# A change to a kernel

A Trainium2 kernel in Tile for eight cores. Each change is traced through the code before it is run; then its result is given, and at the end why.

## The inputs

From the reference program:

~~~python
kernel_name = 'mk_decoder_postln_d1_seqx_r8_0d24fe'
~~~

The reference program's inputs, by name, type and shape, before any split over the cores:

~~~text
x: bfloat16 [16, 100, 128]
ctx_1024: bfloat16 [16, 1444, 128]
L0_attn_Wh: bfloat16 [128, 128]
L0_attn_bh: bfloat16 [128]
L0_attn_Wq: bfloat16 [128, 128]
L0_attn_bq: bfloat16 [128]
L0_attn_Wk: bfloat16 [128, 128]
L0_attn_bk: bfloat16 [128]
L0_attn_Wv: bfloat16 [128, 128]
L0_attn_bv: bfloat16 [128]
L0_attn_beta: bfloat16 [128]
L0_attn_ln_w: bfloat16 [128]
L0_attn_ln_b: bfloat16 [128]
L0_attn_Wo: bfloat16 [128, 128]
L0_attn_bo: bfloat16 [128]
L0_xattn_qln_g: bfloat16 [128]
L0_xattn_qln_b: bfloat16 [128]
L0_xattn_kvln_g: bfloat16 [128]
L0_xattn_kvln_b: bfloat16 [128]
L0_xattn_Wq: bfloat16 [128, 128]
L0_xattn_Wk: bfloat16 [128, 128]
L0_xattn_Wv: bfloat16 [128, 128]
L0_xattn_Wg: bfloat16 [128, 128]
L0_xattn_bg: bfloat16 [128]
L0_xattn_Wo: bfloat16 [128, 128]
L0_ffn_Wr: bfloat16 [128, 8]
L0_ffn_Wg: bfloat16 [8, 128, 512]
L0_ffn_Wu: bfloat16 [8, 128, 512]
L0_ffn_Wd: bfloat16 [8, 512, 128]
~~~

## The kernel

This version passes the check below.

~~~python
import math
import numpy as np
import ml_dtypes
import concourse.tile as tile
from concourse import bass, mybir
N_CORES = 8
NB = 2
NQ = 100
C = 128
NH = 16
KEYS = 1444
NT = 11
REM = KEYS - NT * 128
NE = 8
HID = 512
EPS = 1e-5
NEG = -3e38
HALF = 8 * NQ
DEPTH_SCALE = 1.0 / math.sqrt(12)
F32 = mybir.dt.float32
BF16 = mybir.dt.bfloat16
ALU = mybir.AluOpType
ACT = mybir.ActivationFunctionType
I32 = mybir.dt.int32
DEN_LO, DEN_HI = 1e-25, 1e30
C_ID = 0
C_M144 = 128
C_HM = C_M144 + 144
C_END = C_HM + 4
def _consts():
    a = np.zeros((128, C_END), np.float32)
    a[:, C_ID:C_ID + 128] = np.eye(128)
    j = np.arange(128)
    a[:, C_M144:C_M144 + 128] = (j[:, None] % NH) == (j[None, :] % NH)
    a[:, C_M144 + 128:C_M144 + 144] = (j[:, None] % NH) == np.arange(NH)[None, :]
    for i in range(4):
        a[:, C_HM + i] = ((j % 32) // 8) == i
    return a.astype(ml_dtypes.bfloat16)
def input_shard_spec():
    ax = ("core_a", "core_b", "hbm")
    return {"x": (ax, None, None), "ctx_1024": (ax, None, None)}
def kernel(tc, ins, outs):
    nc = tc.nc
    x, ctx, out = ins["x"], ins["ctx_1024"], outs[0]
    V, S, G, T = nc.vector, nc.scalar, nc.gpsimd, nc.tensor
    consts_d = nc.inline_tensor(_consts())
    from contextlib import ExitStack
    with ExitStack() as es:
        cp = es.enter_context(tc.sbuf_pool(name="cp", bufs=1))
        wk = es.enter_context(tc.sbuf_pool(name="wk", bufs=2))
        pp = es.enter_context(tc.sbuf_pool(name="pp", bufs=4))
        ps = es.enter_context(tc.psum_pool(name="ps", bufs=2))
        def row(name):
            return ins[name][:].unsqueeze(0)
        def col(name):
            return ins[name][:].unsqueeze(1)
        xs = cp.tile([NQ, NB, C], BF16, name="xs")
        nc.sync.dma_start(out=xs[:], in_=x[:, :, :].rearrange("b n c -> n b c"))
        cst = cp.tile([128, C_END], BF16, name="cst")
        S.dma_start(out=cst[:], in_=consts_d[:])
        ident = cst[:, C_ID:C_ID + 128]
        m144 = cst[:, C_M144:C_M144 + 144]
        hmask = cst[:, C_HM:C_HM + 4]
        brow = cp.tile([1, 7, 128], BF16, name="brow")
        BK, BQ, BV, BH, BETA, BO, BG = range(7)
        for i, nm in ((BK, "attn_bk"), (BV, "attn_bv"), (BQ, "attn_bq"), (BH, "attn_bh"), (BETA, "attn_beta")):
            G.dma_start(out=brow[:, i, :], in_=row("L0_" + nm))
        wkvh = cp.tile([128, 3, 128], BF16, name="wkvh")
        wq = cp.tile([128, 128], BF16, name="wq")
        xw = cp.tile([128, 5, 128], BF16, name="xw")
        XQ, XK, XV, XG, XO = range(5)
        cx = cp.tile([128, 23, C], BF16, name="cx")
        wo = cp.tile([128, 128], BF16, name="wo")
        lnw_b = cp.tile([NQ, 128], BF16, name="lnw_b")
        lnb_b = cp.tile([NQ, 128], BF16, name="lnb_b")
        lncol = cp.tile([128, 4], BF16, name="lncol")
        def load_ctx(b, t0, n, eng):
            s0 = 12 * b + t0
            eng.dma_start(out=cx[:, s0:s0 + n, :],
                          in_=ctx[b, 128 * t0:128 * (t0 + n), :].rearrange("(p t) d -> p t d", t=n))
        V.memset(cx[:, 11, :], 0.0)
        nc.sync.dma_start(out=wkvh[:, 0, :], in_=ins["L0_attn_Wk"][:, :])
        nc.sync.dma_start(out=wkvh[:, 1, :], in_=ins["L0_attn_Wv"][:, :])
        nc.sync.dma_start(out=wq[:], in_=ins["L0_attn_Wq"][:, :])
        load_ctx(0, 0, 4, nc.sync)
        nc.sync.dma_start(out=wkvh[:, 2, :], in_=ins["L0_attn_Wh"][:, :])
        nc.sync.dma_start(out=lnw_b[:], in_=ins["L0_attn_ln_w"][:].partition_broadcast(NQ))
        nc.sync.dma_start(out=lnb_b[:], in_=ins["L0_attn_ln_b"][:].partition_broadcast(NQ))
        nc.sync.dma_start(out=xw[:, XK, :], in_=ins["L0_xattn_Wk"][:, :])
        nc.sync.dma_start(out=wo[:], in_=ins["L0_attn_Wo"][:, :])
        nc.sync.dma_start(out=xw[:, XQ, :], in_=ins["L0_xattn_Wq"][:, :])
        nc.sync.dma_start(out=xw[:, XV, :], in_=ins["L0_xattn_Wv"][:, :])
        G.dma_start(out=brow[:, BO, :], in_=row("L0_attn_bo"))
        for i, nm in enumerate(["kvln_g", "kvln_b", "qln_g", "qln_b"]):
            G.dma_start(out=lncol[:, i:i + 1], in_=col("L0_xattn_" + nm))
        G.dma_start(out=brow[:, BG, :], in_=row("L0_xattn_bg"))
        load_ctx(0, 4, 7, nc.sync)
        nc.sync.dma_start(out=xw[:, XG, :], in_=ins["L0_xattn_Wg"][:, :])
        nc.sync.dma_start(out=xw[:, XO, :], in_=ins["L0_xattn_Wo"][:, :])
        nc.sync.dma_start(out=cx[0:REM, 11, :], in_=ctx[0, 128 * NT:KEYS, :])
        nc.sync.dma_start(out=cx[64:64 + REM, 11, :], in_=ctx[1, 128 * NT:KEYS, :])
        load_ctx(1, 0, 11, nc.sync)
        wr = cp.tile([128, NE], BF16, name="wr")
        nc.sync.dma_start(out=wr[:], in_=ins["L0_ffn_Wr"][:, :])
        wg = cp.tile([128, NE, HID], BF16, name="wg")
        wu = cp.tile([128, NE, HID], BF16, name="wu")
        wd = cp.tile([128, NE, HID], BF16, name="wd")
        for h in range(2):
            e = slice(4 * h, 4 * h + 4)
            nc.sync.dma_start(out=wg[:, e, :], in_=ins["L0_ffn_Wg"][e].rearrange("e c h -> c e h"))
            nc.sync.dma_start(out=wu[:, e, :], in_=ins["L0_ffn_Wu"][e].rearrange("e c h -> c e h"))
            nc.sync.dma_start(out=wd[:, e, :].rearrange("p e (t c) -> p e t c", t=4),
                              in_=ins["L0_ffn_Wd"][e].rearrange("e (p t) c -> p e t c", t=4))
        ones = cp.tile([1, 2 * NQ], BF16, name="ones")
        V.memset(ones[:], 1.0)
        vo = cp.tile([NQ, NB, 144], BF16, name="vo")
        V.memset(vo[:, :, 128:144], 1.0)
        tw = cp.tile([1, 4], F32, name="tw")
        S.activation(tw[:, 0:1], ones[:, 0:1], ACT.Sigmoid)
        vext = cp.tile([128, 24, NH, 9], BF16, name="vext")
        V.memset(vext[:, 0:11, :, 8], 1.0)
        V.memset(vext[:, 12:23, :, 8], 1.0)
        for s_, k0 in ((11, 0), (23, 64)):
            G.memset(vext[:, s_, :, :], 0.0)
            G.memset(vext[k0:k0 + REM, s_, :, 8], 1.0)
        xhT = cp.tile([128, 23, 128], BF16, name="xhT")
        neghalf = cp.tile([128, 4], F32, name="neghalf")
        V.memset(neghalf[:], -0.5)
        epsc = cp.tile([128, 2], F32, name="epsc")
        V.memset(epsc[:, 0:1], EPS)
        V.memset(epsc[:, 1:2], EPS * EPS / (1.0 + EPS))
        Pb = [cp.tile([128, HALF + 28], BF16, name="P%d" % i) for i in range(4)]
        for i in range(4):
            G.memset(Pb[i][:, HALF:HALF + 28], 0.0)
        def psm(nm="mm", shape=(128, 512), dt=F32):
            return ps.tile(list(shape), dt, name=nm, tag="mm", bufs=2)
        def psp(nm="pp", shape=(128, 512), dt=F32):
            return ps.tile(list(shape), dt, name=nm, tag="pp", bufs=1)
        def pss():
            return ps.tile([128, 2, 512], F32, name="ss", tag="ss")
        def bn(src, nm):
            st = wk.tile([NQ, 6], F32, name="st" + nm)
            mv = wk.tile([NQ, 2], F32, name="mv" + nm)
            V.bn_stats(st[:], src)
            V.bn_aggr(mv[:], st[:])
            return mv
        def rsqrt(dst, var, eps):
            p, n = var.shape[0], var.shape[1]
            ve = wk.tile([128, 4], F32, name="ve")
            G.tensor_scalar_add(ve[0:p, 0:n], var, eps)
            G.tensor_tensor(out=dst, in0=ve[0:p, 0:n], in1=neghalf[0:p, 0:n], op=ALU.pow)
        xT = cp.tile([128, NB, NQ], BF16, name="xT")
        ks = cp.tile([NQ, NB, 128], BF16, name="ks")
        qT = cp.tile([128, NB, NQ], BF16, name="qT")
        hw = cp.tile([NQ, NB, 128], F32, name="hw")
        hb = cp.tile([NQ, NB, 128], F32, name="hb")
        hmf = cp.tile([128, 4], F32, name="hmf")
        wkm = cp.tile([128, 4, 128], BF16, name="wkm")
        A = cp.tile([128, 4, 512], BF16, name="A")
        wT = cp.tile([128, 3, 128], BF16, name="wT")
        lnf = cp.tile([128, 4], F32, name="lnf")
        Us = [[cp.tile([128, 400], BF16, name="U%d%d" % (b, g)) for g in range(4)] for b in range(NB)]
        x1s = [cp.tile([NQ, 128], F32, name="x1_%d" % b) for b in range(NB)]
        gates = [cp.tile([NQ, 128], F32, name="gate%d" % b) for b in range(NB)]
        x2s = [cp.tile([NQ, 128], F32, name="x2_%d" % b) for b in range(NB)]
        x2bs = [cp.tile([NQ, 128], BF16, name="x2b_%d" % b) for b in range(NB)]
        x2Ts = [cp.tile([128, NQ], BF16, name="x2T_%d" % b) for b in range(NB)]
        xcs = [cp.tile([128, NE, NQ], BF16, name="xc_%d" % b) for b in range(NB)]
        cws = [cp.tile([NQ, NE], F32, name="cw_%d" % b) for b in range(NB)]
        D = {}
        def phase_a(b):
            xb = xs[:, b, :]
            p2 = psm()
            T.matmul(p2[:, 0:144], lhsT=ks[:, b, :], rhs=vo[:, b, :], start=True, stop=True)
            M = wk.tile([128, 144], BF16, name="M")
            V.tensor_mul(M[:], p2[:, 0:144], m144)
            yield "kv"
            p3 = psm()
            T.matmul(p3[0:NQ, 0:144], lhsT=qT[:, b, :], rhs=M[:], start=True, stop=True)
            yield "num"
            r = wk.tile([NQ, 16], F32, name="rden")
            V.reciprocal(r[:], p3[0:NQ, 128:144])
            at = wk.tile([NQ, 128], F32, name="at")
            V.tensor_mul(at[:].rearrange("p (m h) -> p m h", h=NH),
                         p3[0:NQ, 0:128].rearrange("p (m h) -> p m h", h=NH),
                         r[:].unsqueeze(1).to_broadcast([NQ, 8, NH]))
            mv = bn(at[:], "a")
            rs = wk.tile([NQ, 1], F32, name="rsa")
            rsqrt(rs[:], mv[:, 1:2], EPS)
            yield "stat"
            if b:
                yield
            V.scalar_tensor_tensor(at[:], in0=at[:], scalar=mv[:, 0:1], in1=hw[:, b, :],
                                   op0=ALU.subtract, op1=ALU.mult)
            yield "stt"
            gt = wk.tile([NQ, 128], BF16, name="gt")
            V.scalar_tensor_tensor(gt[:], in0=at[:], scalar=rs[:], in1=hb[:, b, :], op0=ALU.mult, op1=ALU.add)
            yield "gt"
            p4 = psm()
            T.matmul(p4[0:NQ, 0:128], lhsT=ones[:, 0:NQ], rhs=brow[:, BO, :], start=True, stop=False)
            pg = psm("gTp", (128, NQ), BF16)
            T.transpose(pg[:], gt[:], ident[0:NQ, 0:NQ])
            yield "T"
            gT = wk.tile([128, NQ], BF16, name="gT")
            V.tensor_copy(gT[:], pg[:])
            yield "gT"
            T.matmul(p4[0:NQ, 0:128], lhsT=gT[:], rhs=wo[:], start=False, stop=True)
            yield "wo"
            y = wk.tile([NQ, 128], F32, name="ya")
            V.scalar_tensor_tensor(y[:], in0=p4[0:NQ, 0:128], scalar=0.0, in1=xb, op0=ALU.max, op1=ALU.add)
            yield from phase_a2(b, y)
        def phase_a2(b, y):
            mv = bn(y[:], "b")
            r2 = wk.tile([NQ, 2], F32, name="r2")
            rsqrt(r2[:, 0:1], mv[:, 1:2], EPS * EPS / (1.0 + EPS))
            yield "stat2"
            if b:
                yield
            z = wk.tile([NQ, 128], BF16, name="z")
            V.tensor_scalar(z[:], y[:], mv[:, 0:1], r2[:, 0:1], op0=ALU.subtract, op1=ALU.mult)
            yield "z"
            pz = psm("zTp", (128, NQ), BF16)
            T.transpose(pz[:], z[:], ident[0:NQ, 0:NQ])
            yield "zT"
            qn = wk.tile([128, NQ], BF16, name="qn")
            V.tensor_scalar(qn[:], pz[:], lnf[:, 2:3], lnf[:, 3:4], op0=ALU.mult, op1=ALU.add)
            D["a", b] = (y, mv, r2, qn)
            yield "qn"
        def make_u(b):
            qn = D["a", b][3]
            ups = []
            for g in range(4):
                up = psm()[:] if g < 2 or b else pss()[:, 0, :] if g == 2 else psp()[:]
                for i in range(4):
                    T.matmul(up[:, NQ * i:NQ * i + NQ], lhsT=A[:, g, 128 * i:128 * i + 128], rhs=qn[:],
                             start=True, stop=True)
                    if b and (4 * g + i) % 3 == 2 and i < 3:
                        yield
                if b == 0 and g % 2 == 0:
                    S.copy(out=Us[b][g][:], in_=up[:, 0:400])
                else:
                    V.tensor_copy(Us[b][g][:], up[:, 0:400])
                if b == 0 or g == 2:
                    yield
        def phase_b(b):
            y, mv, r2, qn = D["a", b]
            p6 = psm()
            T.matmul(p6[0:NQ, 0:128], lhsT=ones[:, 0:NQ], rhs=brow[:, BG, :], start=True, stop=False)
            T.matmul(p6[0:NQ, 0:128], lhsT=qn[:], rhs=wT[:, 1, :], start=False, stop=True)
            yield
            S.activation(gates[b][:], p6[0:NQ, 0:128], ACT.Tanh, scale=0.5)
            for _ in range(5):
                yield
            rsqrt(r2[:, 1:2], mv[:, 1:2], EPS)
            G.tensor_scalar(x1s[b][:], y[:], mv[:, 0:1], r2[:, 1:2], op0=ALU.subtract, op1=ALU.mult)
            G.tensor_scalar(gates[b][:], gates[b][:], 1.0, 0.5, op0=ALU.add, op1=ALU.mult)
            yield
        groups = {0: (0, 2), 6: (2, 2), 1: (4, 4), 2: (8, 4), 3: (12, 4), 4: (16, 4), 5: (20, 3)}
        def pbn(gi, t):
            t0, n = groups[gi]
            if t == 0:
                D["p", gi] = (wk.tile([128, 4, 6], F32, name="cst6"), wk.tile([128, 4, 2], F32, name="cmv", bufs=3),
                              wk.tile([128, 4], F32, name="crs", bufs=3))
            if t < n:
                V.bn_stats(D["p", gi][0][:, t, :], cx[:, t0 + t, :])
        def paggr(gi):
            t0, n = groups[gi]
            st, mv, rs = D["p", gi]
            for t in range(n):
                V.bn_aggr(mv[:, t, :], st[:, t, :])
            rsqrt(rs[:, 0:n], mv[:, 0:n, 1], EPS)
        def pnorm(gi, ts, eng):
            t0, n = groups[gi]
            st, mv, rs = D["p", gi]
            if ("xh", gi) not in D:
                D["xh", gi] = wk.tile([128, 4, 128], BF16, name="xh")
            xh = D["xh", gi]
            for t in ts:
                if t < n:
                    eng.tensor_scalar(xh[:, t, :], cx[:, t0 + t, :], mv[:, t, 0:1], rs[:, t:t + 1],
                                      op0=ALU.subtract, op1=ALU.mult)
        def ptrans(gi):
            t0, n = groups[gi]
            pt = psp("xhTp", (128, 4, 128), BF16)
            for t in range(n):
                T.transpose(pt[:, t, :], D["xh", gi][:, t, :], ident)
                if t == n - 1:
                    V.tensor_scalar(xhT[:, t0:t0 + n, :], pt[:, 0:n, :], lnf[:, 0:1], lnf[:, 1:2],
                                    op0=ALU.mult, op1=ALU.add)
                    if gi == 2:
                        V.memset(xhT[:, 11, REM:64], 0.0)
                        V.memset(xhT[:, 11, 64 + REM:128], 0.0)
                yield
        def vproj(gi):
            t0, n = groups[gi]
            pv = psp()
            for t in range(n):
                T.matmul(pv[:, 128 * t:128 * t + 128], lhsT=xhT[:, t0 + t, :], rhs=wT[:, 0, :], start=True, stop=True)
                if t < n - 1:
                    yield
            m = 3 if gi == 2 else n
            V.tensor_copy(vext[:, t0:t0 + m, :, 0:8],
                          pv[:, 0:128 * m].rearrange("p (t h e) -> p t h e", h=NH, e=8))
            if gi == 2:
                for s_, k0 in ((11, 0), (23, 64)):
                    V.tensor_copy(vext[k0:k0 + REM, s_, :, 0:8],
                                  pv[k0:k0 + REM, 384:512].rearrange("p (h e) -> p h e", e=8))
            yield
        SC = 1.0 / math.sqrt(8.0)
        def score(k, slot, half, parts):
            P = Pb[k % 4]
            sp = pss()
            for g2 in range(2):
                for (b, k0, kn) in parts:
                    T.matmul(sp[k0:k0 + kn, g2, 0:400], lhsT=xhT[:, slot, k0:k0 + kn],
                             rhs=Us[b][2 * half + g2][:], start=True, stop=True, tile_position=(0, k0))
            S.activation(P[:, 0:HALF].rearrange("p (g c) -> p g c", g=2), sp[:, :, 0:400], ACT.Exp, scale=SC)
        def apply(k, slot, half, parts):
            P = Pb[k % 4]
            for (b, k0, kn) in parts:
                vs = 23 if k0 else slot
                for h in range(8):
                    hh = 8 * half + h
                    T.matmul(acc[:, b, 9 * hh:9 * hh + 9], lhsT=P[:, NQ * h:NQ * h + 128],
                             rhs=vext[:, vs, hh, :], start=(k == 0 and h == 0),
                             stop=(slot == (11 if b == 0 else 22)), skip_group_check=True)
        def layernorm(y, dsts):
            mv = bn(y, "c")
            rs = wk.tile([NQ, 1], F32, name="rsc")
            rsqrt(rs[:], mv[:, 1:2], EPS)
            yield 2
            for d in dsts:
                V.tensor_scalar(d, y, mv[:, 0:1], rs[:], op0=ALU.subtract, op1=ALU.mult)
        def psa(nm="ch", shape=(128, 512), dt=F32):
            return ps.tile(list(shape), dt, name=nm, tag="acc", bufs=1)
        acs = cp.tile([NQ, NB, 144], F32, name="acs")
        okt = cp.tile([NQ, NB, NH], BF16, name="okt")
        okc = cp.tile([128, 1], BF16, name="okc")
        V.memset(okc[:], 1.0)
        okr = cp.tile([1, 1], I32, name="okr")
        chy = [cp.tile([NQ, 128], F32, name="chy%d" % b) for b in range(NB)]
        chm = [cp.tile([NQ, 2], F32, name="chm%d" % b) for b in range(NB)]
        chr_ = [cp.tile([NQ, 1], F32, name="chr%d" % b) for b in range(NB)]
        def safe(b):
            den = acs[:, b, 8::9]
            lo = wk.tile([NQ, NH], F32, name="lo")
            V.tensor_scalar(lo[:], den, DEN_LO, None, op0=ALU.is_ge)
            V.scalar_tensor_tensor(okt[:, b, :], in0=den, scalar=DEN_HI, in1=lo[:], op0=ALU.is_le, op1=ALU.mult)
        def exact(b):
            ua = wk.tile([128, NH, NQ], BF16, name="ua", bufs=1)
            for g in range(4):
                V.tensor_copy(ua[:, 4 * g:4 * g + 4, :].rearrange("c h q -> c (h q)"), Us[b][g][:])
            r0 = 64 * b
            with tc.For_i(0, NH) as h:
                us = wk.tile([128, NQ], BF16, name="us", bufs=1)
                V.tensor_copy(us[:], ua[:, bass.ds(h, 1), :].rearrange("c o q -> c (o q)"))
                sc = wk.tile([NQ, 12, 128], F32, name="sc", bufs=1)
                pr = wk.tile([NQ, 12, 128], BF16, name="pr", bufs=1)
                V.memset(sc[:, 11, :], NEG)
                for n, (s0, c0, cn, d0) in enumerate(((12 * b, 0, 512, 0), (12 * b + 4, 0, 512, 512),
                                                     (12 * b + 8, 0, 384, 1024), (11, r0, REM, 1408 + r0))):
                    st = psa("sx") if n % 2 else psp("sx")
                    T.matmul(st[0:NQ, 0:cn], lhsT=us[:],
                             rhs=xhT[:].rearrange("c t k -> c (t k)")[:, 128 * s0 + c0:128 * s0 + c0 + cn],
                             start=True, stop=True)
                    V.tensor_copy(sc[:].rearrange("q t k -> q (t k)")[:, d0:d0 + cn], st[0:NQ, 0:cn])
                nm = wk.tile([NQ, 1], F32, name="nmax", bufs=1)
                V.tensor_reduce(out=nm[:], in_=sc[:], op=ALU.max, axis=mybir.AxisListType.XY)
                V.tensor_scalar_mul(nm[:], nm[:], -SC)
                S.activation(pr[:], sc[:], ACT.Exp, scale=SC, bias=nm[:])
                pT = wk.tile([128, 12, NQ], BF16, name="pT", bufs=1)
                ve = wk.tile([128, 12, 9], BF16, name="vec", bufs=1)
                V.tensor_copy(ve[:], vext[:, 12 * b:12 * b + 12, bass.ds(h, 1), :].rearrange("k t o e -> k t (o e)"))
                for c in range(3):
                    pt = psp("pTp", (128, 4, NQ), BF16)
                    for t in range(4):
                        T.transpose(pt[:, t, :], pr[:, 4 * c + t, :], ident[0:NQ, 0:NQ])
                    V.tensor_copy(pT[:, 4 * c:4 * c + 4, :], pt[:])
                po = psa("pvp")
                for t in range(12):
                    T.matmul(po[0:NQ, 0:9], lhsT=pT[:, t, :], rhs=ve[:, t, :], start=(t == 0), stop=(t == 11))
                V.tensor_copy(acs[:, b, :].rearrange("q (h e) -> q h e", e=9)[:, bass.ds(h, 1), :]
                              .rearrange("q o e -> q (o e)"), po[0:NQ, 0:9])
        def post_attn(b, pst, fresh=True):
            if fresh:
                V.tensor_copy(acs[:, b, :], acc[0:NQ, b, :])
                yield
            t9 = acs[:, b, :].rearrange("q (h e) -> q h e", e=9)
            r = wk.tile([NQ, NH], F32, name="rx")
            V.reciprocal(r[:], t9[:, :, 8])
            yg = wk.tile([NQ, NH, 8], F32, name="yg")
            V.tensor_mul(yg[:], t9[:, :, 0:8], r[:].unsqueeze(2).to_broadcast([NQ, NH, 8]))
            yb = wk.tile([NQ, 128], BF16, name="yb")
            V.tensor_mul(yb[:], yg[:].rearrange("q h e -> q (h e)"), gates[b][:])
            yield
            py = pst("yTp", (128, NQ), BF16)
            T.transpose(py[:], yb[:], ident[0:NQ, 0:NQ])
            yT = wk.tile([128, NQ], BF16, name="yT")
            V.tensor_copy(yT[:], py[:])
            yield
            po = pst("wop")
            T.matmul(po[0:NQ, 0:128], lhsT=yT[:], rhs=wT[:, 2, :], start=True, stop=True)
            y, mv, rs = chy[b], chm[b], chr_[b]
            V.tensor_add(y[:], po[0:NQ, 0:128], x1s[b][:])
            yield
            st = wk.tile([NQ, 6], F32, name="stc")
            V.bn_stats(st[:], y[:])
            V.bn_aggr(mv[:], st[:])
            rsqrt(rs[:], mv[:, 1:2], EPS)
            yield
            V.tensor_scalar(x2bs[b][:], y[:], mv[:, 0:1], rs[:], op0=ALU.subtract, op1=ALU.mult)
            yield
            px = pst("x2Tp", (128, NQ), BF16)
            T.transpose(px[:], x2bs[b][:], ident[0:NQ, 0:NQ])
            V.tensor_copy(x2Ts[b][:], px[:])
            yield
            V.tensor_scalar(x2s[b][:], y[:], mv[:, 0:1], rs[:], op0=ALU.subtract, op1=ALU.mult)
            pr = pst("lgp")
            T.matmul(pr[0:NQ, 0:NE], lhsT=x2Ts[b][:], rhs=wr[:], start=True, stop=True)
            yield
            lg = wk.tile([NQ, NE], F32, name="lg")
            V.tensor_copy(lg[:], pr[0:NQ, 0:NE])
            mx = wk.tile([NQ, 8], F32, name="mx")
            V.max(mx[:], lg[:])
            nm = wk.tile([NQ, 1], F32, name="nmx")
            V.tensor_scalar(nm[:], mx[:, 0:1], mx[:, 1:2], -0.5, op0=ALU.add, op1=ALU.mult)
            mk = wk.tile([NQ, NE], F32, name="mk")
            V.tensor_scalar(mk[:], lg[:], mx[:, 1:2], 0.5 * DEPTH_SCALE, op0=ALU.is_ge, op1=ALU.mult)
            yield
            th = wk.tile([NQ, NE], F32, name="th")
            S.activation(th[:], lg[:], ACT.Tanh, bias=nm[:])
            V.scalar_tensor_tensor(cws[b][:], in0=th[:], scalar=1.0, in1=mk[:], op0=ALU.add, op1=ALU.mult)
            yield
        def scale_x(b, pst):
            dg = wk.tile([NQ, NE, NQ], BF16, name="dg")
            for k in range(2):
                V.tensor_mul(dg[:, 4 * k:4 * k + 4, :], ident[0:NQ, 0:NQ].unsqueeze(1).to_broadcast([NQ, 4, NQ]),
                             cws[b][:, 4 * k:4 * k + 4].unsqueeze(2).to_broadcast([NQ, 4, NQ]))
                yield
            for k in range(2):
                pc = pst()
                T.matmul(pc[:, 0:400], lhsT=x2bs[b][:], rhs=dg[:, 4 * k:4 * k + 4, :].rearrange("q e n -> q (e n)"),
                         start=True, stop=True)
                V.tensor_copy(xcs[b][:, 4 * k:4 * k + 4, :].rearrange("c e n -> c (e n)"), pc[:, 0:400])
                yield
        def lagged(g):
            for n, _ in enumerate(g):
                yield
                if n == 3:
                    yield
        mine = [cp.tile([NQ, C], BF16, name="mine%d" % b) for b in range(NB)]
        class Ffn:
            def __init__(self, b, late):
                self.b, self.late, self.ps, self.h, self.s, self.c = b, late, {}, {}, {}, {}
                self.po, self.y, self.n = None, x2s[b], 0
            def g(self, e, slot):
                self.ps[e] = slot
                for t in range(4):
                    T.matmul(slot[0][:, NQ * t:NQ * t + NQ], lhsT=wg[:, e, t::4], rhs=x2Ts[self.b][:],
                             start=True, stop=True)
            def u(self, e):
                for t in range(4):
                    T.matmul(self.ps[e][1][:, NQ * t:NQ * t + NQ], lhsT=wu[:, e, t::4],
                             rhs=x2Ts[self.b][:] if e < self.late else xcs[self.b][:, e, :], start=True, stop=True)
            def gu(self, e, again=False):
                if again:
                    slot = self.ps[e]
                elif (8 * self.b + e) % 3 == 0:
                    slot = (psm()[:], psm()[:])
                else:
                    t = pss()
                    slot = (t[:, 0, :], t[:, 1, :])
                self.g(e, slot)
                self.u(e)
            def silu(self, e):
                if e not in self.s:
                    self.s[e] = wk.tile([128, 400], BF16, name="sg", bufs=6)
                S.activation(self.s[e][:], self.ps[e][0][:, 0:400], ACT.Silu)
            def mul(self, e):
                if e not in self.h:
                    self.h[e] = wk.tile([128, 400], BF16, name="hh", bufs=6)
                V.tensor_mul(self.h[e][:], self.s[e][:], self.ps[e][1][:, 0:400])
            def copy(self, e):
                if e not in self.c:
                    self.c[e] = wk.tile([128, 400], BF16, name="ub", bufs=3)
                S.copy(out=self.c[e][:], in_=self.ps[e][1][:, 0:400])
            def mul_pool(self, e):
                if e not in self.h:
                    self.h[e] = wk.tile([128, 400], BF16, name="hh", bufs=6)
                G.tensor_mul(self.h[e][:], self.s[e][:], self.c[e][:])
            def down(self, e):
                late = e < self.late
                if late:
                    po = psa("dn")
                else:
                    po = self.po = self.po or psp("facc")
                for t in range(4):
                    T.matmul(po[0:NQ, 0:128], lhsT=self.h[e][:, NQ * t:NQ * t + NQ],
                             rhs=wd[:, e, 128 * t:128 * t + 128], start=(t == 0 and (late or self.n == self.late)),
                             stop=(t == 3 and (late or self.n == NE - 1)))
                self.n += 1
                self.h[e] = po
            def add(self, e):
                y = wk.tile([NQ, 128], F32, name="yl", bufs=2)
                V.scalar_tensor_tensor(y[:], in0=self.h[e][0:NQ, 0:128], scalar=cws[self.b][:, e:e + 1],
                                       in1=self.y[:], op0=ALU.mult, op1=ALU.add)
                self.y = y
            def residual(self):
                y = wk.tile([NQ, 128], F32, name="yf")
                V.tensor_add(y[:], self.po[0:NQ, 0:128], self.y[:])
                self.y = y
            def stats(self):
                self.mv = bn(self.y[:], "c")
                self.rs = wk.tile([NQ, 1], F32, name="rsc")
                rsqrt(self.rs[:], self.mv[:, 1:2], EPS)
            def norm(self):
                V.tensor_scalar(mine[self.b][:], self.y[:], self.mv[:, 0:1], self.rs[:], op0=ALU.subtract, op1=ALU.mult)
            def final(self):
                mv = bn(self.y[:], "c")
                sd = wk.tile([NQ, 1], F32, name="sd")
                S.activation(sd[:], mv[:, 1:2], ACT.Sqrt, bias=epsc[0:NQ, 0:1])
                V.reciprocal(sd[:], sd[:])
                V.tensor_scalar(mine[self.b][:], self.y[:], mv[:, 0:1], sd[:], op0=ALU.subtract, op1=ALU.mult)
        def weights_a():
            for i in range(4):
                S.mul(wkm[:, i, :], xw[:, XK, :], hmf[:, i:i + 1])
        def weights_b():
            for gp in range(2):
                pa = pss()
                for g2 in range(2):
                    g = 2 * gp + g2
                    T.matmul(pa[:, g2, :], lhsT=xw[32 * g:32 * g + 32, XQ, :],
                             rhs=wkm[32 * g:32 * g + 32, :, :].rearrange("p i d -> p (i d)"),
                             start=True, stop=True, tile_position=(32 * g, 0))
                S.copy(out=A[:, 2 * gp:2 * gp + 2, :], in_=pa[:])
        def weights_c(ks_):
            pt = psm("wTp", (128, 3, 128), BF16)
            for k in ks_:
                T.transpose(pt[:, k, :], xw[:, (XV, XG, XO)[k], :], ident)
            V.tensor_copy(out=wT[:, ks_[0]:ks_[-1] + 1, :],
                          in_=pt[:, ks_[0]:ks_[-1] + 1, :])
        def pull(g, n=1):
            for _ in range(n):
                if next(g, "end") == "end":
                    return
        def chain(*gs):
            for g in gs:
                yield from g
        man = es.enter_context(tc.manual_schedule())
        jk = ps.tile([128, 512], F32, name="junk", tag="acc", bufs=1)
        def warm(n):
            for _ in range(n):
                T.matmul(jk[:, 0:128], lhsT=cst[:, 0:128], rhs=cst[:, 0:128], start=True, stop=True)
        ptx = psm("xTp", (128, NB, NQ), BF16)
        for b in range(NB):
            T.transpose(ptx[:, b, :], xs[:, b, :], ident[0:NQ, 0:NQ])
        V.tensor_copy(xT[:], ptx[:])
        V.tensor_copy(hmf[:], hmask)
        pkv = [pss() for b in range(NB)]
        def proj(o, b, wi, rows):
            for j, rr in enumerate(rows):
                T.matmul(o, lhsT=ones[:, 0:NQ], rhs=brow[:, rr, :], start=(j == 0), stop=False)
            T.matmul(o, lhsT=xT[:, b, :], rhs=wkvh[:, wi, :], start=False, stop=True)
            return o
        ko = proj(pkv[0][0:NQ, 0, 0:128], 0, 0, [BK])
        S.activation(ks[:, 0, :], ko, ACT.Sigmoid)
        vp = psm("vp")
        proj(vp[0:NQ, 0:128], 0, 1, [BV])
        V.tensor_copy(vo[:, 0, 0:128], vp[0:NQ, 0:128])
        pq = psp("pq")
        T.matmul(pq[:, 0:200], lhsT=brow[:, BQ, :], rhs=ones[:], start=True, stop=False)
        T.matmul(pq[:, 0:200], lhsT=wq[:], rhs=xT[:].rearrange("c b q -> c (b q)"), start=False, stop=True)
        S.activation(qT[:].rearrange("c b q -> c (b q)"), pq[:, 0:200], ACT.Sigmoid)
        pbn(0, 0)
        p2 = psm()
        T.matmul(p2[:, 0:144], lhsT=ks[:, 0, :], rhs=vo[:, 0, :], start=True, stop=True)
        M = wk.tile([128, 144], BF16, name="M")
        V.tensor_mul(M[:], p2[:, 0:144], m144)
        h0 = proj(pkv[1][0:NQ, 0, 0:128], 0, 2, [BH, BETA])
        hb0 = wk.tile([NQ, 128], BF16, name="hb0", bufs=1)
        V.tensor_mul(hb0[:], h0, lnb_b[:])
        p3 = psm()
        T.matmul(p3[0:NQ, 0:144], lhsT=qT[:, 0, :], rhs=M[:], start=True, stop=True)
        r = wk.tile([NQ, 16], F32, name="rden")
        V.reciprocal(r[:], p3[0:NQ, 128:144])
        aa = wk.tile([NQ, 128], F32, name="at")
        V.tensor_mul(aa[:].rearrange("p (m h) -> p m h", h=NH),
                     p3[0:NQ, 0:128].rearrange("p (m h) -> p m h", h=NH),
                     r[:].unsqueeze(1).to_broadcast([NQ, 8, NH]))
        V.tensor_mul(hw[:, 0, :], h0, lnw_b[:])
        mva = bn(aa[:], "a")
        k1 = proj(pkv[0][0:NQ, 0, 0:128], 1, 0, [BK])
        ph = psm("hbTp", (128, NQ), BF16)
        T.transpose(ph[:], hb0[:], ident[0:NQ, 0:NQ])
        hbT = wk.tile([128, NQ], BF16, name="hbT", bufs=1)
        S.copy(out=hbT[:], in_=ph[:])
        S.activation(ks[:, 1, :], k1, ACT.Sigmoid)
        rs = wk.tile([NQ, 1], F32, name="rsa")
        rsqrt(rs[:], mva[:, 1:2], EPS)
        at_ = wk.tile([NQ, 128], BF16, name="atb", bufs=1)
        V.scalar_tensor_tensor(at_[:], in0=aa[:], scalar=mva[:, 0:1], in1=hw[:, 0, :],
                               op0=ALU.subtract, op1=ALU.mult)
        pP2 = psp("pP2")
        T.matmul(pP2[0:NQ, 0:128], lhsT=ones[:, 0:NQ], rhs=brow[:, BO, :], start=True, stop=False)
        T.matmul(pP2[0:NQ, 0:128], lhsT=hbT[:], rhs=wo[:], start=False, stop=True)
        P2 = wk.tile([NQ, 128], F32, name="P2", bufs=1)
        S.copy(out=P2[:], in_=pP2[0:NQ, 0:128])
        weights_a()
        pg = psm("gTp", (128, NQ), BF16)
        T.transpose(pg[:], at_[:], ident[0:NQ, 0:NQ])
        gT = wk.tile([128, NQ], BF16, name="gT")
        V.tensor_copy(gT[:], pg[:])
        p4 = psm()
        T.matmul(p4[0:NQ, 0:128], lhsT=gT[:], rhs=wo[:], start=True, stop=True)
        pbn(0, 1)
        paggr(0)
        ya = wk.tile([NQ, 128], F32, name="ya")
        V.scalar_tensor_tensor(ya[:], in0=p4[0:NQ, 0:128], scalar=rs[:], in1=P2[:], op0=ALU.mult, op1=ALU.add)
        V.scalar_tensor_tensor(ya[:], in0=ya[:], scalar=0.0, in1=xs[:, 0, :], op0=ALU.max, op1=ALU.add)
        a0 = phase_a2(0, ya)
        S.activation(tw[:, 1:2], epsc[0:1, 0:1], ACT.Exp)
        weights_b()
        pull(a0)
        V.tensor_copy(lnf[:], lncol[:])
        V.tensor_scalar_mul(lnf[:, 2:3], lnf[:, 2:3], (1.0 + EPS) ** -0.5)
        pnorm(0, [0, 1], V)
        weights_c([0])
        warm(8)
        pull(a0)
        for _ in ptrans(0):
            pass
        pull(a0)
        warm(3)
        pull(a0)
        for _ in vproj(0):
            pass
        pbn(6, 0)
        pbn(6, 1)
        paggr(6)
        for _ in make_u(0):
            pass
        a1 = phase_a(1)
        steps = []
        for t in range(NT):
            for half in range(2):
                steps.append((t, half, [(0, 0, 128)]))
        for half in range(2):
            steps.append((11, half, [(0, 0, 64), (1, 64, 64)]))
        for t in range(NT):
            for half in range(2):
                steps.append((12 + t, half, [(1, 0, 128)]))
        fill = {}
        def at(k, g, n=100):
            for i in range(k, k + n):
                fill.setdefault(i, []).append(g)
        def call(f, *args):
            f(*args)
            yield
        def twice(g):
            while next(g, "end") != "end":
                next(g, "end")
                yield
        def vh1(c0, wi, rows):
            o = psm("vh")[0:NQ, 0:128]
            proj(o, 1, wi, rows)
            if c0 == 0:
                V.tensor_copy(vo[:, 1, 0:128], o)
            else:
                V.tensor_mul(hw[:, 1, :], o, lnw_b[:])
                V.tensor_mul(hb[:, 1, :], o, lnb_b[:])
        a1 = phase_a(1)
        at(0, call(pnorm, 6, [0, 1], V), 1)
        at(1, twice(ptrans(6)), 1)
        for t in range(4):
            at(t // 2, call(pbn, 1, t), 1)
        at(1, call(paggr, 1), 1)
        at(2, call(vh1, 0, 1, [BV]), 1)
        at(3, twice(vproj(6)), 1)
        at(3, call(pnorm, 1, [0], G), 1)
        at(4, call(pnorm, 1, [1, 2, 3], V), 1)
        at(4, call(vh1, 128, 2, [BH, BETA]), 1)
        at(5, twice(ptrans(1)), 2)
        v1 = vproj(1)
        at(7, twice(v1), 1)
        at(7, twice(v1), 1)
        a1u = chain(a1, make_u(1))
        for k in (3, 5, 6, 7, 7, 8, 11, 11, 12, 12, 14, 14, 15, 15):
            at(k, a1u, 1)
        at(16, a1u)
        at(9, call(weights_c, [1, 2]))
        at(13, phase_b(0))
        at(26, phase_b(1))
        plan = {2: ((5, 5, 5, 5), 5, (7, 7, 10, 10), (11, 11, 12, 12), (13, 14)),
                3: ((10, 10, 11, 11), 12, (12, 13, 17, 17), (17, 18, 18, 19), (21, 21)),
                4: ((18, 18, 19, 19), 20, (21, 21, 22, 24), (25, 26, 27, 28), (30, 31)),
                5: ((24, 24, 25), 26, (27, 27, 28), (33, 34, 35), (37, 38))}
        for g, (kb, ka, kn, kt, kv) in plan.items():
            for t, k in enumerate(kb):
                at(k, call(pbn, g, t), 1)
            at(ka, call(paggr, g), 1)
            for t, k in enumerate(kn):
                at(k, call(pnorm, g, [t], G if t < (2 if g < 4 else 3) else V), 1)
            pt_, vp_ = ptrans(g), twice(vproj(g))
            for k in kt:
                at(k, pt_, 1)
            for k in kv:
                at(k, vp_, 1)
        at(35, call(safe, 0), 1)
        pc0 = chain(post_attn(0, psm), scale_x(0, psm))
        for k in (25, 25, 27, 29, 30, 32, 34, 36, 37, 38, 39, 41, 43, 44):
            at(k, pc0, 1)
        for k, st in enumerate(steps):
            score(k, *st)
            if k == 1:
                acc = ps.tile([128, 2, 144], F32, name="acc", tag="acc", bufs=1)
            if k >= 2:
                apply(k - 2, *steps[k - 2])
            for g in fill.get(k, []):
                pull(g)
        for k in (44, 45):
            apply(k, *steps[k])
        for k in range(46, 90):
            for g in fill.get(k, []):
                pull(g)
        every = [cp.tile([NQ, N_CORES, C], BF16, name="every%d" % b) for b in range(NB)]
        with tc.collective(replica_groups=[list(range(8))], shared_outs=[e[:] for e in every], sems=2) as cc:
            def send(b):
                cc.remote_dma_broadcast_einops(every[b][:], mine[b][:], remote_sem=cc.sems[b],
                                               repeat="R p f -> S p R f")
            def store(b):
                cc.wait_inc(cc.sems[b], 16, acquire=[every[b][:]])
                o = out[b::2, :, :].rearrange("r n c -> n r c")
                nc.sync.dma_start(out=o[0:96], in_=every[b][0:96])
                S.dma_start(out=o[96:NQ], in_=every[b][96:NQ])
            S.activation(tw[:, 3:4], epsc[0:1, 0:1], ACT.Silu)
            f0, f1 = Ffn(0, 0), Ffn(1, 3)
            c1 = post_attn(1, psa)
            def c(n=1):
                pull(c1, n)
            def mm2():
                return (psm()[:], psm()[:])
            f0.gu(0)
            f0.gu(1)
            c()
            safe(1)
            f0.silu(0)
            f0.silu(1)
            pk = psp("okp")
            T.matmul(pk[0:1, 0:NB * NH], lhsT=okc[0:NQ, :], rhs=okt[:].rearrange("q b h -> q (b h)"),
                     start=True, stop=True)
            V.tensor_reduce(out=okr[:], in_=pk[0:1, 0:NB * NH], op=ALU.min, axis=mybir.AxisListType.X)
            f0.gu(2)
            safe_rows = nc.values_load(okr[0:1, 0:1])
            with tc.If(safe_rows != NQ):
                for b in range(NB):
                    exact(b)
                for _ in chain(post_attn(0, psa, False), scale_x(0, psa)):
                    pass
                for e in range(3):
                    f0.gu(e, True)
                f0.silu(0)
                f0.silu(1)
            f0.mul(0)
            f0.copy(1)
            f0.silu(2)
            c()
            f0.gu(3)
            f0.mul_pool(1)
            f0.down(0)
            f0.silu(3)
            f0.copy(3)
            f0.mul(2)
            f0.gu(4)
            f0.silu(4)
            c()
            f0.mul_pool(3)
            f0.down(2)
            c()
            f0.gu(5)
            f0.silu(5)
            f0.copy(5)
            c()
            f0.down(1)
            f0.mul(4)
            f0.gu(6)
            f0.silu(6)
            f0.down(3)
            c()
            f0.mul_pool(5)
            f0.gu(7)
            f0.silu(7)
            f0.down(4)
            c()
            f0.mul(6)
            c()
            f1.gu(0)
            f1.silu(0)
            f0.down(5)
            c()
            f0.mul(7)
            f1.gu(1)
            f0.down(6)
            c()
            f1.silu(1)
            f1.copy(1)
            f1.mul(0)
            dg = wk.tile([NQ, NE - 3, NQ], BF16, name="dg1", bufs=1)
            G.tensor_mul(dg[:], ident[0:NQ, 0:NQ].unsqueeze(1).to_broadcast([NQ, NE - 3, NQ]),
                         cws[1][:, 3:NE].unsqueeze(2).to_broadcast([NQ, NE - 3, NQ]))
            f0.down(7)
            f0.residual()
            f0.stats()
            f1.gu(2)
            f1.silu(2)
            f1.mul_pool(1)
            f1.down(0)
            f1.mul(2)
            px = psp("xcp")
            T.matmul(px[:, 0:500], lhsT=x2bs[1][:], rhs=dg[:].rearrange("q e n -> q (e n)"), start=True, stop=True)
            S.copy(out=xcs[1][:, 3:NE, :].rearrange("c e n -> c (e n)"), in_=px[:, 0:500])
            f1.add(0)
            f0.norm()
            send(0)
            f1.gu(3)
            f1.silu(3)
            f1.copy(3)
            f1.down(2)
            f1.gu(4)
            f1.silu(4)
            f1.mul_pool(3)
            f1.mul(4)
            f1.add(2)
            f1.gu(5)
            f1.silu(5)
            f1.copy(5)
            f1.down(1)
            f1.mul_pool(5)
            f1.down(4)
            f1.add(1)
            f1.gu(6)
            f1.silu(6)
            f1.mul(6)
            f1.down(3)
            f1.gu(7)
            f1.silu(7)
            S.activation(tw[:, 2:3], epsc[0:1, 0:1], ACT.Sqrt)
            f1.mul(7)
            f1.down(6)
            f1.down(5)
            f1.down(7)
            store(0)
            f1.residual()
            f1.final()
            send(1)
            store(1)
~~~

## The check

Each version is built for the chip and then run in the instruction-level simulator with its race detector on. The run must end, and the outputs must be finite and agree with the reference within bounds. A version can fail by a data race, a semaphore race, a deadlock, NaN or inf, wrong values, a read of memory that it has not written, or a refusal by the build. The simulator fills memory that was never written with NaN and refuses most reads of bytes that still belong to an earlier tile. Tile gives a tile its slot at its first write; tiles of one tag take their slots in the order in which the code first writes them, while other ready work may be reordered; a deadlock over slots is found when the kernel is built.

## Change 1, to the kernel above

~~~diff
--- before.py
+++ after.py
@@ -409,12 +409,12 @@
             rsqrt(rs[:], mv[:, 1:2], EPS)
             yield
             V.tensor_scalar(x2bs[b][:], y[:], mv[:, 0:1], rs[:], op0=ALU.subtract, op1=ALU.mult)
+            V.tensor_scalar(x2s[b][:], y[:], mv[:, 0:1], rs[:], op0=ALU.subtract, op1=ALU.mult)
             yield
             px = pst("x2Tp", (128, NQ), BF16)
             T.transpose(px[:], x2bs[b][:], ident[0:NQ, 0:NQ])
             V.tensor_copy(x2Ts[b][:], px[:])
             yield
-            V.tensor_scalar(x2s[b][:], y[:], mv[:, 0:1], rs[:], op0=ALU.subtract, op1=ALU.mult)
             pr = pst("lgp")
             T.matmul(pr[0:NQ, 0:NE], lhsT=x2Ts[b][:], rhs=wr[:], start=True, stop=True)
             yield
@@ -462,10 +462,10 @@
                 for t in range(4):
                     T.matmul(self.ps[e][1][:, NQ * t:NQ * t + NQ], lhsT=wu[:, e, t::4],
                              rhs=x2Ts[self.b][:] if e < self.late else xcs[self.b][:, e, :], start=True, stop=True)
-            def gu(self, e, again=False):
+            def gu(self, e, again=False, mm=False):
                 if again:
                     slot = self.ps[e]
-                elif (8 * self.b + e) % 3 == 0:
+                elif mm:
                     slot = (psm()[:], psm()[:])
                 else:
                     t = pss()
@@ -474,11 +474,11 @@
                 self.u(e)
             def silu(self, e):
                 if e not in self.s:
-                    self.s[e] = wk.tile([128, 400], BF16, name="sg", bufs=6)
+                    self.s[e] = wk.tile([128, 400], BF16, name="sg", bufs=8)
                 S.activation(self.s[e][:], self.ps[e][0][:, 0:400], ACT.Silu)
             def mul(self, e):
                 if e not in self.h:
-                    self.h[e] = wk.tile([128, 400], BF16, name="hh", bufs=6)
+                    self.h[e] = wk.tile([128, 400], BF16, name="hh", bufs=8)
                 V.tensor_mul(self.h[e][:], self.s[e][:], self.ps[e][1][:, 0:400])
             def copy(self, e):
                 if e not in self.c:
@@ -486,7 +486,7 @@
                 S.copy(out=self.c[e][:], in_=self.ps[e][1][:, 0:400])
             def mul_pool(self, e):
                 if e not in self.h:
-                    self.h[e] = wk.tile([128, 400], BF16, name="hh", bufs=6)
+                    self.h[e] = wk.tile([128, 400], BF16, name="hh", bufs=8)
                 G.tensor_mul(self.h[e][:], self.s[e][:], self.c[e][:])
             def down(self, e):
                 late = e < self.late
@@ -733,13 +733,13 @@
                 nc.sync.dma_start(out=o[0:96], in_=every[b][0:96])
                 S.dma_start(out=o[96:NQ], in_=every[b][96:NQ])
             S.activation(tw[:, 3:4], epsc[0:1, 0:1], ACT.Silu)
-            f0, f1 = Ffn(0, 0), Ffn(1, 3)
+            f0, f1 = Ffn(0, 0), Ffn(1, 4)
             c1 = post_attn(1, psa)
             def c(n=1):
                 pull(c1, n)
             def mm2():
                 return (psm()[:], psm()[:])
-            f0.gu(0)
+            f0.gu(0, mm=True)
             f0.gu(1)
             c()
             safe(1)
@@ -760,94 +760,96 @@
                     f0.gu(e, True)
                 f0.silu(0)
                 f0.silu(1)
+            f0.copy(1)
+            c()
+            f0.silu(2)
+            f0.gu(5)
+            f0.mul_pool(1)
+            f0.silu(5)
+            f0.mul(2)
+            c()
+            f0.copy(5)
+            f0.down(1)
             f0.mul(0)
-            f0.copy(1)
-            f0.silu(2)
-            c()
+            c()
+            f0.mul_pool(5)
             f0.gu(3)
-            f0.mul_pool(1)
+            c()
+            f0.gu(6)
+            f0.silu(3)
+            f0.gu(4, mm=True)
+            f0.silu(6)
+            f0.down(5)
+            f0.copy(3)
+            f0.mul(6)
             f0.down(0)
-            f0.silu(3)
-            f0.copy(3)
-            f0.mul(2)
-            f0.gu(4)
             f0.silu(4)
-            c()
+            f0.down(2)
             f0.mul_pool(3)
-            f0.down(2)
-            c()
-            f0.gu(5)
-            f0.silu(5)
-            f0.copy(5)
-            c()
-            f0.down(1)
-            f0.mul(4)
-            f0.gu(6)
-            f0.silu(6)
+            c()
+            f0.down(6)
+            f0.copy(4)
+            c()
+            f0.gu(7)
+            f0.mul_pool(4)
+            c()
+            f1.gu(2)
+            f0.silu(7)
+            c()
             f0.down(3)
-            c()
-            f0.mul_pool(5)
-            f0.gu(7)
-            f0.silu(7)
+            f1.silu(2)
+            f0.mul(7)
+            f1.gu(0, mm=True)
+            c()
+            f1.copy(2)
             f0.down(4)
-            c()
-            f0.mul(6)
-            c()
-            f1.gu(0)
+            f0.down(7)
+            dg = wk.tile([NQ, NE - 4, NQ], BF16, name="dg1", bufs=1)
+            G.tensor_mul(dg[:], ident[0:NQ, 0:NQ].unsqueeze(1).to_broadcast([NQ, NE - 4, NQ]),
+                         cws[1][:, 4:NE].unsqueeze(2).to_broadcast([NQ, NE - 4, NQ]))
             f1.silu(0)
-            f0.down(5)
-            c()
-            f0.mul(7)
             f1.gu(1)
-            f0.down(6)
-            c()
+            f0.residual()
+            f1.mul(0)
+            f1.gu(3)
             f1.silu(1)
+            f1.mul_pool(2)
+            f0.stats()
+            px = psp("xcp")
+            T.matmul(px[:, 0:400], lhsT=x2bs[1][:], rhs=dg[:].rearrange("q e n -> q (e n)"), start=True, stop=True)
+            f1.silu(3)
+            f1.down(0)
+            S.copy(out=xcs[1][:, 4:NE, :].rearrange("c e n -> c (e n)"), in_=px[:, 0:400])
+            f1.mul(3)
             f1.copy(1)
-            f1.mul(0)
-            dg = wk.tile([NQ, NE - 3, NQ], BF16, name="dg1", bufs=1)
-            G.tensor_mul(dg[:], ident[0:NQ, 0:NQ].unsqueeze(1).to_broadcast([NQ, NE - 3, NQ]),
-                         cws[1][:, 3:NE].unsqueeze(2).to_broadcast([NQ, NE - 3, NQ]))
-            f0.down(7)
-            f0.residual()
-            f0.stats()
-            f1.gu(2)
-            f1.silu(2)
+            f1.gu(7, mm=True)
+            f1.add(0)
+            f1.gu(4)
             f1.mul_pool(1)
-            f1.down(0)
-            f1.mul(2)
-            px = psp("xcp")
-            T.matmul(px[:, 0:500], lhsT=x2bs[1][:], rhs=dg[:].rearrange("q e n -> q (e n)"), start=True, stop=True)
-            S.copy(out=xcs[1][:, 3:NE, :].rearrange("c e n -> c (e n)"), in_=px[:, 0:500])
-            f1.add(0)
+            f1.silu(7)
             f0.norm()
             send(0)
-            f1.gu(3)
-            f1.silu(3)
-            f1.copy(3)
+            f1.gu(6)
+            f1.silu(4)
+            f1.mul(7)
             f1.down(2)
-            f1.gu(4)
-            f1.silu(4)
-            f1.mul_pool(3)
-            f1.mul(4)
+            f1.silu(6)
+            f1.gu(5, mm=True)
             f1.add(2)
-            f1.gu(5)
+            f1.copy(4)
+            f1.mul(6)
+            f1.down(1)
             f1.silu(5)
-            f1.copy(5)
-            f1.down(1)
-            f1.mul_pool(5)
+            S.activation(tw[:, 2:3], epsc[0:1, 0:1], ACT.Sqrt)
+            f1.mul_pool(4)
+            f1.down(7)
+            f1.add(1)
+            f1.down(6)
+            f1.mul(5)
+            f1.down(3)
+            f1.add(3)
             f1.down(4)
-            f1.add(1)
-            f1.gu(6)
-            f1.silu(6)
-            f1.mul(6)
-            f1.down(3)
-            f1.gu(7)
-            f1.silu(7)
-            S.activation(tw[:, 2:3], epsc[0:1, 0:1], ACT.Sqrt)
-            f1.mul(7)
-            f1.down(6)
             f1.down(5)
-            f1.down(7)
             store(0)
             f1.residual()
             f1.final()
~~~

### Trace

1. The diff, in order.
 - `post_attn`: the `x2s[b]` write moves up two stages, beside the `x2bs[b]` write.
 - `gu`: the choice between tag `mm` and tag `ss` is now the argument `mm`, no longer `(8 * self.b + e) % 3`.
 - Tags `sg` and `hh`: `bufs` goes from 6 to 8.
 - `Ffn(1, 3)` becomes `Ffn(1, 4)`; `f0.gu(0, mm=True)`.
 - The body after the `If`: new order of `gu`, `silu`, `copy`, `mul`, `mul_pool`, `down` and `c()`. `dg1` and `xcp` shrink to experts 4..7, and `f1.add(3)` is new. Tags touched: `mm`, `ss`, `pp`, `acc`, `ub`, `yl`.

2. The `x2s` move. Its inputs `y`, `mv` and `rs` are `chy[b]`, `chm[b]` and `chr_[b]`, written two stages earlier or more. Readers are `f.add` and `f.residual`, which come later. The destination is a dedicated `cp` tile. This closes on the stage order.

3. Does `c1` still reach every stage before its readers? `post_attn(1, psa)` has ten yields: acs, yb, yT, y, stats, x2bs/x2s, x2Ts, lgp, mask, cws. One `c()` comes before the `If` and is followed by `safe(1)`, which reads acs. Nine more follow. The eighth falls after `f0.mul_pool(4)`, so `x2Ts[1]` (seventh) exists before `f1.gu(2)`. The tenth falls after `f1.gu(0, mm=True)`, before `dg` reads `cws[1][:, 4:NE]`. Closed.

4. Do the slots of `ss` (two slots) cycle without a wait on a later release?
 - e1 and e2 of f0 take the two.
 - f0.gu(5) follows silu(1) and copy(1).
 - f0.gu(3) follows silu(2) and mul(2).
 - f0.gu(6) follows silu(5) and copy(5).
 - f0.gu(7) follows silu(3) and copy(3).
 - f1.gu(2) follows f0.silu(6) and f0.mul(6).
 - f1.gu(1) follows f0.silu(7) and f0.mul(7).
 - f1.gu(3) follows f1.silu(2) and f1.copy(2).
 - f1.gu(4) follows f1.silu(1) and f1.copy(1).
 - f1.gu(6) follows f1.silu(3) and f1.mul(3).
 
 No cycle here.

5. Tag `mm`, taken as a pair. f0.e0 is freed by silu(0) and mul(0) before f0.gu(4). That is freed by silu(4) and copy(4) before f1.gu(0). That is freed by silu(0) and mul(0) before f1.gu(7). That is freed by silu(7) and mul(7) before f1.gu(5). Closed by program order.

6. Tag `acc`, one slot. The last `c1` use, `lgp`, is read at stage nine, before f1.down(0). Then come down(0), add(0), down(2), add(2), down(1), add(1), down(3), add(3). Each `add` reads the bank before the next late `down`. No deadlock.

7. Tag `pp`, one slot, outside the `If`: `okp`, then f0's `facc` (first written by f0.down(1)), read by f0.residual; then `xcp`, read by the `S.copy` into `xcs[1]`; then f1's `facc`. Each reader precedes the next first write. `xcp` covers columns 0:400 on 128 partitions, inside one 2 KiB bank. f1.gu(7), gu(4), gu(6) and gu(5) all come after the copy that writes `xcs[1][:, 4:NE]`.

8. SBUF tiles. Each `mul_pool` (f0: 1, 5, 3, 4; f1: 2, 1, 4) follows the matching `silu` and `copy`, and reads only SBUF, as GpSimd needs. `ub` has three slots and the copies are consumed in order. Growth from `bufs=8` is four times 800 bytes, less the shrink of `dg1`; small. `yl` with two slots: each `add` reads the one before. Nothing is found.

9. Accumulation flags of `down`. `start=(t == 0 and (late or self.n == self.late))`, with `self.n += 1` on every call, late or not. For f0, `late` is 0 and the order is 1, 0, 5, 2, 6, 3, 4, 7. down(1) has n = 0 and starts; down(7) has n = 7 and stops. Correct.

10. The same count for f1 with `late` 4. The order is 0, 2, 1, 7, 6, 3, 4, 5:
 - down(0) n = 0, down(2) n = 1, down(1) n = 2, each a late group of its own on `acc`.
 - down(7) n = 3: not late, and 3 is not 4, so `start` is False for all four matmuls. This is the first write of f1's `facc`.
 - down(6) n = 4: `start` is True at t = 0.
 - down(3) n = 5, late. down(4) n = 6. down(5) n = 7, stop.
 
 The counter meets the flag only if all four late downs come first, and here down(3) comes after down(7) and down(6).

11. What does down(7) add to? The preceding tenant of the one `pp` bank is `xcp`, whose matmul had `start=True` and wrote columns 0:400 on all partitions, setting those bits. The Trainium skill's PSUM page states that a matmul without `first_mm` accumulates where the bit is set, and that ScalarE reads or writes never change bits. So `po[0:NQ, 0:128]` of down(7) adds onto bytes that `xcp` left: an accumulating read of another tile's data, in a new tile nothing has started. Unlike `apply`, this call does not pass `skip_group_check=True`.

12. If that read were let through, down(6) at t = 0 clears the bits and overwrites columns 0:128. Expert 7's sum would then vanish from batch 1, and `f1.residual` would add a finite but wrong value for every token routed to expert 7. Either way the group is broken on every schedule, since `n` is fixed by program text.

13. Weighing. Slots, stage counts, operands and space close in steps 2 to 8. The certain fault is the start flag of f1.down(7). It is met first as an accumulation onto the bytes of `xcp`, which the simulator refuses to read as they belong to an earlier tile. On a chip the lost expert would follow, as wrong values. The forecast is a failure on the stale read, with wrong values as the close alternative.

Verdict before the run: it reads memory that it has not written, or goes out of bounds (chance of passing: 3 in 100).

### Result

The version read memory that it had not written, or went out of bounds.

~~~text
concourse.bass_interp.WorkerFailure: Worker process crashed during simulation: 1 (exit code 1), 2 (exit code 1), 3 (exit code 1), 4 (exit code 1), 5 (exit code 1), 6 (exit code 1), 7 (exit code 1), 8 (exit code 1)
Worker 1 raised RuntimeError: Attempt to read data for psum tensor facc_1857 (id: 155) accessed memory that's potentially conflicting with
- xcp_1770 (line 138, id: 145)
(The other workers' errors are in this exception's `raised`, and on stderr.)
~~~

## Trying a fix

Steps 10 and 11 found it: `facc_1857` is f1's bank, first written by `f1.down(7)` with `start` False, over `xcp_1770`. A repair can tie `start` to the bank's first `down`, whatever the late order; testing `self.po` keeps the new order. `stop` already holds, since `f1.down(5)` is last.

~~~diff
--- before.py
+++ after.py
@@ -491,4 +491,5 @@
             def down(self, e):
                 late = e < self.late
+                first = late or self.po is None
                 if late:
                     po = psa("dn")
@@ -497,5 +498,5 @@
                 for t in range(4):
                     T.matmul(po[0:NQ, 0:128], lhsT=self.h[e][:, NQ * t:NQ * t + NQ],
-                             rhs=wd[:, e, 128 * t:128 * t + 128], start=(t == 0 and (late or self.n == self.late)),
+                             rhs=wd[:, e, 128 * t:128 * t + 128], start=(t == 0 and first),
                              stop=(t == 3 and (late or self.n == NE - 1)))
                 self.n += 1
~~~

`first` is read before `self.po` is set, so `f1.down(7)` starts the group and `f1.down(6)`, `f1.down(4)` and `f1.down(5)` add to it; f0 still starts at `down(1)`, and each late call starts its own group. No tile, slot or byte is added. The remaining risk is a second fault that the stopped run hid, in the reordered tail; the slot and stage orders of steps 3 to 8 make that unlikely. Chance of passing: 92 in 100.

The patched version passed the check.

The pass confirms that a start tied to an unset `self.po` cures the fault; the patched version was not run on a chip. It adds no wait and gives up no part of the change. Neither run names the instruction that read the bytes. `stop` still counts every `down` with `self.n == NE - 1`, so an order that ended on a late expert would leave the group without its stop; that place deserves the same care.

## Why change 1 failed

A matmul with `start` clears the bits and overwrites; one without it adds wherever the bits are set, by the Trainium skill's PSUM page. The first matmul into a new tile that was not filled with zeros must therefore start its group. Before the change, late was 3 and f1's downs began 0, 2, 1, 4, so `down(4)` met n == 3. A chip's result would be wrong as well (not run): `f1.down(6)` at n == 4 would erase expert 7's sum from batch 1.

The trace in hindsight. The forecast was right, and steps 10 and 11 decided it. Two steps are false. Step 9 gives f0's order as "1, 0, 5, 2, 6, 3, 4, 7"; the code calls 1, 5, 0, 2, 6, 3, 4, 7, with n = 0 at `down(1)` and n = 7 at `down(7)` unchanged. Step 2 says the inputs are written "two stages earlier or more"; that holds for `y`, but `mv` and `rs` are written in the stage just before. The result settles step 12's either-or: the stale read stopped the run first. The lost expert was never seen in a run; in the patched version `f1.down(7)` starts the group and `f1.down(6)` adds to it.

To carry over. When accumulating calls are reordered or the share that bypasses the accumulator changes, recount the counter behind `start` and `stop` and check that the first matmul into each new PSUM tile starts its group, unless the tile was filled with zeros first.
